# A change to a kernel

A Trainium2 kernel in raw Bass. Each change is traced through the code before it is run; then its result is given, and at the end why.

## The inputs

The reference program's inputs, by name, type and shape:

~~~text
x: float32 [32, 32, 128]
cond_64: float32 [32, 64]
fside_16xSxS_0: float32 [16, 32, 32]
mask_BxS_bk0: bool [32, 32]
mask_BxS_bf1: bool [32, 32]
L0_cond_wt: float32 [8, 128]
L0_cond_wg: float32 [8, 64]
L0_cond_w_gate: float32 [8, 128, 64]
L0_cond_w_up: float32 [8, 128, 64]
L0_cond_w_down: float32 [8, 64, 128]
L0_cond_sw_gate: float32 [128, 128]
L0_cond_sw_up: float32 [128, 128]
L0_cond_sw_down: float32 [128, 128]
L0_ffn_w_gate: float32 [128, 8]
L0_ffn_b_gate: float32 [8]
L0_ffn_W1: float32 [8, 128, 512]
L0_ffn_b1: float32 [8, 512]
L0_ffn_W2: float32 [8, 512, 128]
L0_ffn_b2: float32 [8, 128]
L1_cond_g_in: float32 [128]
L1_cond_null_attn_bias: float32 [16]
L1_cond_Wq: float32 [128, 1024]
L1_cond_Wkv: float32 [128, 128]
L1_cond_Wo: float32 [1024, 128]
L1_cond_g_out: float32 [128]
L1_ffn_gate_w: float32 [8, 128]
L1_ffn_w1: float32 [512, 8, 128]
L1_ffn_b1: float32 [8, 512]
L1_ffn_w2: float32 [128, 8, 512]
L1_ffn_b2: float32 [8, 128]
L2_cond_g_norm: float32 [128]
L2_cond_Wq: float32 [128, 1024]
L2_cond_Wkv: float32 [128, 128]
L2_cond_q_scale: float32 [64]
L2_cond_k_scale: float32 [64]
L2_cond_null_attn_bias: float32 [16]
L2_cond_w0: float32 [1, 128]
L2_cond_b0: float32 [128]
L2_cond_g0: float32 [128]
L2_cond_w1: float32 [128, 128]
L2_cond_b1: float32 [128]
L2_cond_g1: float32 [128]
L2_cond_w2: float32 [128, 16]
L2_cond_b2: float32 [16]
L2_cond_Wout: float32 [1024, 128]
L2_cond_g_out: float32 [128]
L2_ffn_ln1_w: float32 [128]
L2_ffn_ln1_b: float32 [128]
L2_ffn_ln2_w: float32 [128]
L2_ffn_ln2_b: float32 [128]
L2_ffn_w_qkv: float32 [128, 384]
L2_ffn_b_qkv: float32 [384]
L2_ffn_w_o: float32 [128, 128]
L2_ffn_b_o: float32 [128]
L2_ffn_w_gate: float32 [128, 8]
L2_ffn_w1: float32 [8, 128, 512]
L2_ffn_b1: float32 [8, 512]
L2_ffn_w2: float32 [8, 512, 128]
L2_ffn_b2: float32 [8, 128]
L3_cond_wt: float32 [8, 128]
L3_cond_wg: float32 [8, 64]
L3_cond_w_gate: float32 [8, 128, 64]
L3_cond_w_up: float32 [8, 128, 64]
L3_cond_w_down: float32 [8, 64, 128]
L3_cond_sw_gate: float32 [128, 128]
L3_cond_sw_up: float32 [128, 128]
L3_cond_sw_down: float32 [128, 128]
L3_ffn_router_w: float32 [8, 128]
L3_ffn_gate_w: float32 [8, 128, 256]
L3_ffn_gate_b: float32 [8, 256]
L3_ffn_up_w: float32 [8, 128, 256]
L3_ffn_up_b: float32 [8, 256]
L3_ffn_down_w: float32 [8, 256, 128]
L3_ffn_down_b: float32 [8, 128]
~~~

## The kernel

This version passes the check below. Parts that the changes do not touch are left out, as marked.

~~~python
from contextlib import ExitStack
import numpy as np
import concourse.bass as bass
from concourse import mybir
ALU = mybir.AluOpType
ACT = mybir.ActivationFunctionType
F32 = mybir.dt.float32
F16 = mybir.dt.float16
U8 = mybir.dt.uint8
U32 = mybir.dt.uint32
AX_X = mybir.AxisListType.X
P = 128
BATCH = 32
SEQ = 32
TOK = BATCH * SEQ
TILES = TOK // P
HALF = 512
# ... lines 18 to 20 left out
KEYS = SEQ + 1
LN_EPS = 1e-5
FFN_KINDS = {
    0: dict(gated=False, chunks=4, func=ACT.Relu),
    1: dict(gated=False, chunks=4, func=ACT.Gelu_apprx_tanh),
    2: dict(gated=False, chunks=4, func=ACT.Gelu_apprx_tanh),
    3: dict(gated=True, chunks=2, func=ACT.Silu),
}
ROUTERS = {
    "cond0": dict(keep=2, norm=True, eps=1e-20, scale=0.5),
    "ffn0": dict(keep=1, norm=False, eps=0.0, scale=1.0),
    "ffn1": dict(keep=2, norm=False, eps=0.0, scale=1.0),
    "ffn2": dict(keep=2, norm=True, eps=0.0, scale=1.0),
    "cond3": dict(keep=2, norm=True, eps=1e-20, scale=0.5),
    "ffn3": dict(keep=2, norm=True, eps=1e-9, scale=1.0),
}
STAGES = ["cond0", "ffn0", "res0", "pre1", "att1", "post1", "ffn1", "res1", "pre2", "att2", "post2",
          "ln1", "self2", "ln2", "ffn2", "res2", "cond3", "ffn3", "res3"]
def expert_cols(kind):
    c = kind["chunks"]
    n_up = 2 if kind["gated"] else 1
    weights = n_up * c * P + c * P
    return weights, weights + 1 + n_up * c
COND_CHUNKS = 5
# ... lines 45 to 55 stand in the diff
        ("cond0_wg", 8), ("cond3_wg", 8), ("condT", BATCH), ("ffn0_brow", 8), ("ones_row", P),
        ("pre1_g", 1), ("post1_g", 1), ("pre2_g", 1), ("post2_g", 1), ("ln1_g", 1), ("ln1_b", 1), ("ln2_g", 1),
        ("ln2_b", 1), ("nk1", 1), ("nv1", 1), ("nv2", 1), ("qs2", 1), ("ks2", 1),
        ("bq", 1), ("bk", 1), ("bo", 1), ("relw1", P), ("relw2", 16), ("relb2", 1),
    ]:
# ... lines 61 to 64 left out
ROWS = {}
def _row_layout():
    at = 0
    for name, n in [("relw0", P), ("relb0", P), ("relg0", P), ("relb1", P), ("relg1", P), ("nvrow", 64), ("bv", P)]:
# ... lines 69 to 71 left out
N_ROWS = _row_layout()
N_ATT = TOK + P + 64 + 8 * P
Q_ORDER = [(half, g2, h4) for half in range(2) for g2 in range(2) for h4 in range(4)]
Q_BANKS = (3, 5, 6)
N_SELF = 3 * P + 4 * P
class Chain:
# ... lines 78 to 82 left out
    def wait(self):
        self.eng.wait_ge(self.sem, self.n)
    def step(self, ins):
        self.done(ins)
        self.wait()
# ... lines 88 to 95 left out
def splits_at(kind, k, first=False, last=False):
# ... lines 97 to 104 left out
def interleave(st):
    if FFN_KINDS[int(st[3])]["gated"]:
        return dict(mask=0, weights=0, copy=1, transpose=2, spread=3, pieces=4)
    return dict(mask=0, weights=1, copy=4, transpose=4, spread=6, pieces=2)
# ... lines 109 to 113 left out
def signals_of(st):
    if family(st) == "moe":
# ... lines 116 to 121 left out
        return dict(logits=1, lg_sb=1, ex=1, w16=1, wT=1, wTsb=1, spread=wide, spread_sb=wide, split=1,
                    w_dma0=16 * n, w_dma1=16 * second, w_hi0=2 * n, w_hi1=2 * second, w_split0=2 * n,
                    w_split1=2 * second,
                    gate=steps if cond or gated else 0, up=steps, act=steps, hid=steps, down=steps, wtd=outs, acc=outs,
                    rep=1 if cond else 0, weighed=steps - 2 if cond else 0,
# ... lines 127 to 135 stand in the diff
    def __init__(self, sems, before, out):
        self.sems, self.before = dict(sems, out=out), dict(before, out=0)
    def __getitem__(self, name):
        return self.sems[name]
    def at(self, name, n):
        return self.sems[name], n + self.before[name]
def build_program(nc, dram, out, stages=None):
    stages = STAGES if stages is None else stages
    with ExitStack() as ctx:
# ... lines 145 to 149 left out
        rows = sb("rows", [P, N_ROWS])
# ... lines 151 to 155 left out
        keep_mask = sb("keep_mask", [P, BATCH * KEYS])
# ... lines 157 to 172 left out
        big = sb("big", [P, 8 * TOK])
        q2 = sb("q2", [P, 4 * TOK])
# ... lines 175 to 177 left out
        vself = oT[:, 8 * 512:16 * 512]
        bm = sb("bm", [P, TILES * 16 * KEYS])
# ... lines 180 to 190 left out
        rq = sb("rq", [P, BATCH * 4])
# ... lines 192 to 200 left out
        psum = ctx.enter_context(nc.psum_tensor("psum", [P, 8, HALF], F32))
        def sm(name, lo=0, n=None, p=P):
            at, width = SMALL[name]
            n = width - lo if n is None else n
            return small[0:p, at + lo:at + lo + n]
        def rw(name, p=P):
            at, width = ROWS[name]
            return rows[0:p, at:at + width]
        ident = sm("ident")
# ... lines 210 to 215 left out
        for st in stages:
            stage_out = sem(f"{st}_out")
            if st[:3] == "res":
                S[st] = Signals({}, {}, stage_out)
                continue
            fam = family(st)
            if fam not in shared:
                shared[fam] = {n: sem(f"{fam}_{n}") for n in signals_of(st)}
                count[fam] = {n: AHEAD if n in AHEAD_OF else 0 for n in signals_of(st)}
            S[st] = Signals(shared[fam], count[fam], stage_out)
            mine = {n: 0 if st == "att1" and n in ("sq", "ssq", "k_sb", "q2", "ss", "rq") else k
                    for n, k in signals_of(st).items()}
            count[fam] = {n: count[fam][n] + k for n, k in mine.items()}
        dve_chain, act_chain, pool_chain = sem("dve_chain"), sem("act_chain"), sem("pool_chain")
        rel_s = {n: sem(f"rel_{n}") for n in ("h0", "t0", "t0s", "m1", "h1", "t1", "t1s", "m2", "sb", "sq", "si")}
        use_rel = "att2" in stages
        prev = {}
        before = None
        for st in stages:
# ... lines 235 to 237 left out
        for st in stages:
# ... lines 239 to 256 left out
        at = resid
        for st in stages:
# ... lines 259 to 284 left out
        def _(sp):
# ... lines 286 to 290 left out
            sp.dma_start(rows[:, :], dram["rows"].broadcast_to([P, N_ROWS])).then_inc(c_rows, 16)
# ... lines 292 to 300 left out
            if first_att:
                sp.dma_start(att_w[:, :], dram[f"{first_att}_w"])\
                    .then_inc(c_attw1 if first_att == "att1" else c_attw2, 16)
# ... lines 304 to 333 left out
        def _(pool):
            chain = Chain(pool, pool_chain)
            if "moe" in shared:
                for n in AHEAD_OF:
                    pool.sem_inc(shared["moe"][n], AHEAD)
            def attention_masks(layer):
                s = S[f"att{layer}"]
                if layer == 2 and "att1" in stages:
                    pool.memset(kbd[:, :], 0.0).then_inc(s["zeroed"], 1)
                else:
                    chain.step(pool.memset(vbd[:, :], 0.0))
                    pool.memset(kbd[:, :], 0.0).then_inc(s["zeroed"], 1)
# ... lines 346 to 349 left out
                if layer == 2:
                    pool.wait_ge(c_relr, 64)
                    if "att1" in stages:
                        pool.wait_ge(*S["att1"].at("biased", 2 * TILES))
# ... lines 354 to 357 left out
                keys = mask_f[:, :].rearrange("p (b k) -> p b k", k=KEYS)
                chain.step(pool.memset(mask_f[:, :], 0.0))
                src = mask_u8[:, (layer - 1) * TOK:layer * TOK].rearrange("p (b k) -> p b k", k=SEQ)
                chain.step(pool.tensor_scalar(keys[:, :, 0:SEQ], src, -1.0, -MASKED, ALU.add, ALU.mult))
                chain.step(pool.tensor_tensor(brow[:, layer - 1, :, :], brow[:, layer - 1, :, :],
                                              sm("causal").rearrange("p (g k) -> p g k", k=KEYS), ALU.add))
                for t in range(TILES):
                    for g2 in range(2):
                        b = brow[:, layer - 1, 2 * g2:2 * g2 + 2, :].unsqueeze(1).broadcast_to([P, 4, 2, KEYS])
                        m = keys[:, 4 * t:4 * t + 4, :].unsqueeze(2).broadcast_to([P, 4, 2, KEYS])
                        o = bm[:, (2 * t + g2) * 8 * KEYS:(2 * t + g2 + 1) * 8 * KEYS]
                        pool.tensor_tensor(o.rearrange("p (b q k) -> p b q k", b=4, q=2), b, m, ALU.add)\
# ... lines 370 to 384 stand in the diff
                        s3 = s_sb[:, (t + 1) % 3, :].rearrange("p (a k) -> p a k", k=KEYS)
                        pool.tensor_tensor(s3, s3, red[:, 0, (t + 1) % 2, :].unsqueeze(2).broadcast_to([P, 16, KEYS]),
                                           ALU.subtract).then_inc(s["sub"], 1)
                    if t < 0:
                        continue
                    pool.wait_ge(*s.at("rsum", t + 1))
                    if t >= 2:
                        pool.wait_ge(*s.at("pt", t - 1))
                    for g2 in range(2):
                        o = p_sb[:, t % 2, g2 * 256:(g2 + 1) * 256].rearrange("p (q b k) -> p b q k", q=2, b=4)
                        e = s_sb[:, t % 3, g2 * 8 * KEYS:(g2 + 1) * 8 * KEYS].rearrange("p (b q k) -> p b q k", b=4, q=2)
                        w = red[:, 1, t % 2, 8 * g2:8 * g2 + 8].rearrange("p (b q) -> p b q", b=4).unsqueeze(3)\
                            .broadcast_to([P, 4, 2, SEQ])
                        pool.tensor_tensor(o, e[:, :, :, 0:SEQ], w, ALU.mult).then_inc(s["p"], 1)
            def self_attention(st):
                s = S[st]
                for t in range(TILES):
                    pool.wait_ge(*s.at("rsum", t + 1))
                    if t >= 2:
                        pool.wait_ge(*s.at("pt", t - 1))
# ... lines 405 to 408 left out
                    pool.tensor_tensor(o, e, w, ALU.mult).then_inc(s["p"], 1)
# ... lines 410 to 459 left out
            for st in stages:
# ... lines 461 to 463 left out
                if st == "self2":
                    s = S[st]
                    if "att2" in stages:
                        pool.wait_ge(*S["att2"].at("wo", 2))
                    chain.step(pool.memset(q2[:, :], 0.0))
                    pool.memset(vself, 0.0).then_inc(s["zeroed"], 1)
# ... lines 470 to 475 left out
        def _(pe):
            mm = pe.matmul
# ... lines 478 to 503 left out
            def spread(st, first, n):
# ... lines 505 to 508 left out
                for k in range(first, first + n):
# ... lines 510 to 512 left out
                    mm(psum[:, 6 + k % 2, :], sel16[:, (off + e) * P:(off + e + 1) * P],
                       wT16[:, half * HALF:(half + 1) * HALF], start=True, stop=True).then_inc(s["spread"], 1)
# ... lines 515 to 596 left out
            def layer_norm(st):
# ... lines 598 to 603 left out
                for t in (0, 4, 1, 5, 2, 6, 3, 7):
                    pe.wait_ge(*s.at("norm" if t < 4 else "norm_act", t % 4 + 1))
                    last = pe.transpose(psum[:, 2 + t // 4, (t % 4) * P:(t % 4 + 1) * P], tok[:, t, :], ident)
                    if t % 4 == 3:
                        last.then_inc(s["back"], 1)
            def attention(st):
                s = S[st]
                layer = int(st[3])
                src = SRC[st]
                pe.wait_ge(c_attw1 if layer == 1 else c_attw2, 16)
                Wq, Wk, Wv = att_w[:, 0:TOK], att_w[:, TOK:TOK + P], att_w[:, TOK + P:TOK + P + 64]
                Wo = att_w[:, TOK + P + 64:].rearrange("p (c n) -> p c n", c=8)
                for half in range(2):
                    mm(psum[:, half, :], Wk, src[:, half * HALF:(half + 1) * HALF], start=True, stop=True)\
                        .then_inc(s["k"], 1)
                for t in range(TILES):
                    last = mm(psum[:, 2, t * 64:(t + 1) * 64], src[:, t * P:(t + 1) * P], Wv, start=True, stop=True)
                last.then_inc(s["v"], 1)
                def key_norms():
                    pe.wait_ge(*s.at("sq", 1))
                    for k in range(3):
# ... lines 625 to 641 stand in the diff
                        pe.wait_ge(*s.at("q_sb", k - 2))
                    mm(psum[:, Q_BANKS[k % 3], :], Wq[:, c * P:(c + 1) * P], src[:, half * HALF:(half + 1) * HALF],
# ... lines 644 to 652 stand in the diff
                def scores(t):
                    if t >= 2:
                        pe.wait_ge(*s.at("biased", 2 * t - 2))
                    for g2 in range(2):
                        bank = (0, 1, 2, 5)[2 * (t % 2) + g2]
                        for b in range(4):
                            n = 4 * t + b
                            last = mm(psum[:, bank, b * 66:(b + 1) * 66],
                                      big[:, (g2 * BATCH + n) * P:(g2 * BATCH + n + 1) * P],
                                      kbd[:, n * 66:(n + 1) * 66], start=True, stop=True)
                    last.then_inc(s["sc"], 1)
                def transposes(t):
                    pe.wait_ge(*s.at("p", 2 * t + 2))
                    if t >= 2:
                        pe.wait_ge(*s.at("pt_sb", t - 1))
                    for g in range(4):
                        last = pe.transpose(psum[:, 6 + t % 2, g * P:(g + 1) * P], p_sb[:, t % 2, g * P:(g + 1) * P],
                                            ident)
                    last.then_inc(s["pt"], 1)
                def contexts(t):
                    pe.wait_ge(*s.at("pt_sb", t + 1))
                    if t >= 1:
                        pe.wait_ge(*s.at("o", 4 * t))
                    for bp in range(2):
                        v0 = t * 256 + bp * P
                        mm(psum[:, 3 + bp, :], vbd[:, v0:v0 + P], pT[:, t % 2, :], start=True, stop=True)\
                            .then_inc(s["pv"], 1)
                o = oT[:, :].rearrange("p (n c i) -> p c n i", c=8, i=SEQ)
                def project(half, pairs):
                    for c in pairs:
                        last = mm(psum[:, half, :], Wo[:, c, :], o[:, c, 16 * half:16 * half + 16, :],
                                  start=c == 0, stop=c == 7)
                    if c == 7:
# ... lines 686 to 694 stand in the diff
                    if t < TILES:
                        transposes(t)
                    if t >= 1:
                        contexts(t - 1)
                    if t == 6:
# ... lines 700 to 704 left out
            def self_attention(st):
# ... lines 706 to 708 left out
                for half in range(2):
                    for k in range(2):
                        mm(psum[:, 2 * k + half, :], self_w[:, k * P:(k + 1) * P], src[:, half * HALF:(half + 1) * HALF],
                           start=True, stop=True).then_inc(s["qkv"], 1)
                for t in range(TILES):
                    last = mm(psum[:, 4 + t // 4, (t % 4) * P:(t % 4 + 1) * P], src[:, t * P:(t + 1) * P],
                              self_w[:, 2 * P:3 * P], start=True, stop=True)
                last.then_inc(s["qkv"], 1)
                pe.wait_ge(*s.at("q_sb", 1))
                pe.wait_ge(*s.at("k_sb", 1))
                km = q2[:, :].rearrange("p (g t) -> p g t", g=4)
                def scores(t):
                    if t >= 2:
                        pe.wait_ge(*s.at("sub", t - 1))
                    for b in range(4):
                        n = 4 * t + b
                        last = mm(psum[:, t % 2, b * P:(b + 1) * P], big[:, n * P:(n + 1) * P],
                                  km[:, :, n * SEQ:(n + 1) * SEQ], start=True, stop=True)
                    last.then_inc(s["sc"], 1)
                def transposes(t):
                    pe.wait_ge(*s.at("p", t + 1))
                    if t >= 2:
                        pe.wait_ge(*s.at("pt_sb", t - 1))
                    for g in range(4):
                        last = pe.transpose(psum[:, 2 + t % 2, g * P:(g + 1) * P], p_sb[:, t % 2, g * P:(g + 1) * P],
                                            ident)
                    last.then_inc(s["pt"], 1)
# ... lines 736 to 742 stand in the diff
                        v0 = (t * 4 + g) * P
                        last = mm(psum[:, 4 + t % 2, g * P:(g + 1) * P], pT[:, t % 2, g * P:(g + 1) * P],
                                  vself[:, v0:v0 + P], start=True, stop=True)
                    last.then_inc(s["pv"], 1)
                def context_transpose(t):
# ... lines 748 to 750 left out
                    pe.transpose(psum[:, 6 + t % 2, 0:P], tok[:, t, :], ident).then_inc(s["ct"], 1)
# ... lines 752 to 764 left out
                for b in range(4):
# ... lines 766 to 769 left out
                    last.then_inc(s["wo"], 1)
            def relative_bias():
                pe.wait_ge(rel_s["h0"], 1)
                pe.transpose(psum[:, 0, 0:63], rel[0:63, 0, :], sm("ident", 0, 63, 63)).then_inc(rel_s["t0"], 1)
                pe.wait_ge(rel_s["t0s"], 1)
                mm(psum[0:63, 1, 0:P], rel[:, 1, 0:63], sm("relw1"), start=True, stop=True).then_inc(rel_s["m1"], 1)
                pe.wait_ge(rel_s["h1"], 1)
                pe.transpose(psum[:, 2, 0:63], rel[0:63, 2, :], sm("ident", 0, 63, 63)).then_inc(rel_s["t1"], 1)
# ... lines 778 to 806 left out
        def _(dve):
# ... lines 808 to 811 left out
            def router_top(st):
# ... lines 813 to 817 left out
                chain.wait()
                tt(r8(2), r8(0), r8(1)[:, :, 0:1].broadcast_to([P, 8, 8]), ALU.subtract).then_inc(s["lg_sb"], 1)
            def router_mask(st):
# ... lines 821 to 823 left out
                chain.wait()
                chain.step(dve.tensor_copy(rt[:, 6, :], rt_idx[:, :]))
                iota = sm("iota").unsqueeze(1).broadcast_to([P, 8, 8])
# ... lines 827 to 830 left out
                chain.wait()
            def router_weights(st):
                s, r = S[st], ROUTERS[st]
                ex, m0, em = r8(7), r8(3), r8(5)
                dve.wait_ge(*s.at("ex", 1))
# ... lines 836 to 854 left out
            def ffn(st):
# ... lines 856 to 868 left out
                def product(i, k):
# ... lines 870 to 874 left out
                    stt(h32[:, r, :], psum[:, 2 * (k % 2) + 1, :], ub, gate32[:, k % 2, :],
                        ALU.add, ALU.mult).then_inc(s["prod"], 1)
# ... lines 877 to 881 left out
                def weigh(i, y):
# ... lines 883 to 886 left out
                    stt(wtd[:, half, :], psum[:, 4 + half, :], w_bias[:, slot * 12:slot * 12 + 1], w,
                        ALU.add, ALU.mult).then_inc(s["wtd"], 1)
# ... lines 889 to 926 left out
                dve.sem_inc(s["out"], 1)
            def cond_input(st):
                s = S[st]
                dve.tensor_copy(nxt[0:64, :].rearrange("p (b i) -> p b i", i=SEQ),
                                sm("condT", p=64).unsqueeze(2).broadcast_to([64, BATCH, SEQ])).then_inc(s["rep"], 1)
                split_input(st)
            def cond(st, prepared):
# ... lines 934 to 937 left out
                for k in range(2 * COND_CHUNKS + 2):
                    if k < 2 * COND_CHUNKS:
# ... lines 940 to 946 left out
                        stt(h32[:, r, :], psum[:, 2 * (k % 2) + 1, :], 1.0 / WSCALE, h32[:, r, :],
                            ALU.mult, ALU.mult).then_inc(s["prod"], 1)
# ... lines 949 to 957 left out
            def layer_norm(st):
# ... lines 959 to 963 left out
                chain.wait()
# ... lines 965 to 967 left out
                chain.wait()
                dve.sem_inc(s["stats"], 1)
                dve.wait_ge(*s.at("sq", 1))
                chain.step(dve.reciprocal(rstd[:, :], sq8[:, :]))
                stt(nmr[:, :], mv[:, :, 0], -1.0, rstd[:, :], ALU.mult, ALU.mult).then_inc(s["inv"], 1)
                for t in range(TILES // 2):
                    ts(tok[:, t, :], psum[:, t // 4, (t % 4) * P:(t % 4 + 1) * P], mv[:, t, 0:1], rstd[:, t:t + 1],
                       ALU.subtract, ALU.mult).then_inc(s["norm"], 1)
# ... lines 976 to 979 left out
            def attention(st):
                s = S[st]
                layer = int(st[3])
                kv = kbd[:, :].rearrange("p (b q k) -> p b q k", q=2, k=KEYS)
                nk = sm("nk1")
                dve.wait_ge(*s.at("zeroed", 1))
                dve.wait_ge(*s.at("k", 2))
                if layer == 1:
# ... lines 988 to 994 left out
                    chain.wait()
                    dve.sem_inc(s["kk"], 1)
                else:
# ... lines 998 to 1002 left out
                    chain.step(dve.tensor_copy(k33[:, :, SEQ], nk.broadcast_to([P, BATCH])))
                    tt(oT[:, 2 * TOK:2 * TOK + BATCH * KEYS], flat, flat, ALU.mult).then_inc(s["sq"], 1)
                    dve.wait_ge(*s.at("k_sb", 1))
                    nrm = oT[:, 4 * TOK:4 * TOK + BATCH * KEYS]
                    chain.step(ts(nrm, nrm, 1e-12, None, ALU.max))
                    chain.step(dve.reciprocal(nrm, nrm))
                    chain.step(tt(flat, flat, nrm, ALU.mult))
                    chain.step(ts(flat, flat, sm("qs2"), sm("ks2"), ALU.mult, ALU.mult))
# ... lines 1011 to 1013 left out
                    chain.wait()
                    dve.sem_inc(s["kk"], 1)
                dve.wait_ge(*s.at("v", 1))
                vb = vbd[:, :].rearrange("p (t b d) -> p t b d", b=4, d=64)
                for b in range(4):
                    r = slice(32 * b, 32 * b + 32)
                    chain.done(tt(vb[r, :, b, :], psum[r, 2, :].rearrange("p (t d) -> p t d", d=64),
                                  rw("nvrow")[r, :].unsqueeze(1).broadcast_to([32, TILES, 64]), ALU.subtract))
# ... lines 1022 to 1027 stand in the diff
                    chain.step(ts(r, r, 1e-12, None, ALU.max))
                    chain.step(dve.reciprocal(r, r))
                    chain.step(ts(r, r, 8.0, None, ALU.mult))
                dve.wait_ge(*s.at("bm", 2 * TILES))
                for t in range(-1, TILES):
                    if t + 1 < TILES:
                        n = t + 1
                        if layer == 2 and n % 4 == 0:
                            query_scales(n // 4)
                        dve.wait_ge(*s.at("sc", n + 1))
                        if n >= 3:
                            dve.wait_ge(*s.at("p", 2 * (n - 3) + 2))
                        for g2 in range(2):
                            sl = s_sb[:, n % 3, g2 * 8 * KEYS:(g2 + 1) * 8 * KEYS]
                            table = bm[:, (2 * n + g2) * 8 * KEYS:(2 * n + g2 + 1) * 8 * KEYS]
                            src = psum[:, (0, 1, 2, 5)[2 * (n % 2) + g2], 0:8 * KEYS]
                            if layer == 2:
                                w = rqv[:, g2, 4 * n:4 * n + 4, :].rearrange("p b q -> p (b q)").unsqueeze(2)\
                                    .broadcast_to([P, 8, KEYS])
                                chain.step(tt(sl.rearrange("p (a k) -> p a k", k=KEYS),
                                              src.rearrange("p (a k) -> p a k", k=KEYS), w, ALU.mult))
# ... lines 1049 to 1051 left out
                        s3 = s_sb[:, n % 3, :].rearrange("p (a k) -> p a k", k=KEYS)
                        dve.reduce_max(red[:, 0, n % 2, :], s3, AX_X).then_inc(s["rowmax"], 1)
                    if 0 <= t < TILES:
                        dve.wait_ge(*s.at("ex", t + 1))
                        if t >= 2:
                            dve.wait_ge(*s.at("p", 2 * (t - 2) + 2))
                        s3 = s_sb[:, t % 3, :].rearrange("p (a k) -> p a k", k=KEYS)
                        total = red[:, 1, t % 2, :]
                        chain.step(dve.reduce_sum(total, s3, AX_X))
                        dve.reciprocal(total, total).then_inc(s["rsum"], 1)
# ... lines 1062 to 1087 stand in the diff
                        dve.wait_ge(*s.at("sc", n + 1))
                        if n >= 3:
                            dve.wait_ge(*s.at("p", n - 2))
                        s3 = s_sb[:, n % 3, 0:512].rearrange("p (a k) -> p a k", k=SEQ)
                        src = psum[:, n % 2, :].rearrange("p (a k) -> p a k", k=SEQ)
# ... lines 1093 to 1098 stand in the diff
                            dve.wait_ge(*s.at("p", t - 1))
                        s3 = s_sb[:, t % 3, 0:512].rearrange("p (a k) -> p a k", k=SEQ)
                        total = red[:, 1, t % 2, :]
                        chain.step(dve.reduce_sum(total, s3, AX_X))
                        dve.reciprocal(total, total).then_inc(s["rsum"], 1)
                    if t >= 1:
                        m = t - 1
                        dve.wait_ge(*s.at("pv", m + 1))
# ... lines 1107 to 1110 left out
                        chain.wait()
                        dve.sem_inc(s["c"], 1)
                x = keep[:, :].rearrange("p (t b i) -> p t b i", b=4, i=SEQ)
                for b in range(4):
                    dve.wait_ge(*s.at("wo", b + 1))
                    stt(x[:, :, b, :], psum[:, b, 0:256].rearrange("p (t i) -> p t i", i=SEQ), sm("bo"),
                        x[:, :, b, :], ALU.add, ALU.add).then_inc(s["out"], 1)
            def relative_layer(k):
# ... lines 1119 to 1128 left out
                dve.sem_inc(rel_s["sq"], 1)
                dve.wait_ge(rel_s["sq"], 2 * k + 2)
                chain.step(dve.reciprocal(r0, q))
                chain.step(ts(a, a, m[:, 0:1], r0, ALU.subtract, ALU.mult))
                tt(a, a, rw(g_name, n), ALU.mult).then_inc(rel_s["si"], 1)
# ... lines 1134 to 1167 left out
        def _(act):
            chain = Chain(act, act_chain)
            fn = act.activation
            def preload(func):
                chain.step(fn(table_probe[:, :], sm("eps"), func))
            def router(st):
# ... lines 1174 to 1176 left out
                fn(rt[:, 7, :], rt[:, 2, :], ACT.Exp).then_inc(s["ex"], 1)
# ... lines 1178 to 1214 left out
            def ffn(st):
# ... lines 1216 to 1231 left out
                def high_of_product(i, k):
# ... lines 1233 to 1235 left out
                    fn(h_hi[:, r, :], h32[:, r, :], ACT.Copy, scale=1.0 / WSCALE).then_inc(s["high"], 1)
# ... lines 1237 to 1269 left out
            def cond(st):
                s = S[st]
                router(st)
                for k in range(2 * COND_CHUNKS + 2):
# ... lines 1274 to 1281 left out
                    if k >= 2:
# ... lines 1283 to 1289 left out
                        fn(h_hi[:, j % RING, :], h32[:, j % RING, :], ACT.Copy).then_inc(s["high"], 1)
                for half in range(2):
                    act.wait_ge(*s.at("down", 2 * COND_CHUNKS - 1 + half))
                    fn(DST[st][:, half * HALF:(half + 1) * HALF], psum[:, 4 + half, :], ACT.Copy,
                       scale=1.0 / WSCALE).then_inc(s["out"], 1)
            def layer_norm(st):
                s = S[st]
                preload(ACT.Sqrt)
                act.wait_ge(*s.at("stats", 1))
                fn(sq8[:, :], mv[:, :, 1], ACT.Sqrt, bias=sm("eps")).then_inc(s["sq"], 1)
                act.wait_ge(*s.at("inv", 1))
                for t in range(TILES // 2, TILES):
                    fn(tok[:, t, :], psum[:, t // 4, (t % 4) * P:(t % 4 + 1) * P], ACT.Identity,
                       bias=nmr[:, t:t + 1], scale=rstd[:, t:t + 1]).then_inc(s["norm_act"], 1)
                act.wait_ge(*s.at("back", 1))
                kw = dict(bias=sm(f"{st}_b")) if st[:2] == "ln" else {}
                fn(DST[st][:, 0:HALF], psum[:, 2, :], ACT.Identity, scale=sm(f"{st}_g"), **kw).then_inc(s["out"], 1)
            def attention(st):
                s = S[st]
# ... lines 1309 to 1320 stand in the diff
                    if layer == 2 and k == 6:
                        act.wait_ge(*s.at("ssq", 1))
                        for n in range(3):
                            chain.done(fn(oT[:, 4 * TOK + n * 352:4 * TOK + (n + 1) * 352],
                                          psum[:, (0, 1, 7)[n], 0:352], ACT.Sqrt))
                        chain.wait()
                        act.sem_inc(s["k_sb"], 1)
                if layer == 2:
# ... lines 1329 to 1331 left out
                for t in range(-1, TILES + 1):
                    if t + 1 < TILES:
                        act.wait_ge(*s.at("sub", t + 2))
                        e = s_sb[:, (t + 1) % 3, :]
                        fn(e, e, ACT.Exp).then_inc(s["ex"], 1)
                    if 0 <= t < TILES:
                        act.wait_ge(*s.at("pt", t + 1))
                        if t >= 2:
                            act.wait_ge(*s.at("pv", 2 * t - 2))
                        fn(pT[:, t % 2, :], psum[:, 6 + t % 2, :], ACT.Copy).then_inc(s["pt_sb"], 1)
                    if t >= 1:
                        act.wait_ge(*s.at("pv", 2 * t))
                        o = oT[:, :].rearrange("p (t m b g x) -> p t m b g x", t=TILES, m=2, b=2, g=2)
                        for b in range(2):
                            for par in range(2):
                                r, to = slice(64 * b, 64 * b + 64), slice(64 * par, 64 * par + 64)
                                src = psum[r, 3:5, :].rearrange("p m (g q x) -> p m g q x", g=2, q=2)[:, :, :, par, :]
                                fn(o[to, t - 1, :, b, :, :], src, ACT.Identity, bias=sm("nv1")[r, :])\
                                    .then_inc(s["o"], 1)
                for half in range(2):
                    act.wait_ge(*s.at("wo", half + 1))
                    fn(DST[st][:, half * HALF:(half + 1) * HALF], psum[:, half, :], ACT.Copy).then_inc(s["out"], 1)
                if layer == 1 and "att2" in stages:
                    act.wait_ge(*s.at("wo", 2))
                    act.dma_start(att_w[:, :], dram["att2_w"]).then_inc(c_attw2, 16)
            def self_attention(st):
# ... lines 1358 to 1365 stand in the diff
                                      bias=sm("bk")[r, :]))
                chain.wait()
                act.sem_inc(s["k_sb"], 1)
                preload(ACT.Exp)
                for t in range(-1, TILES + 2):
                    if t + 1 < TILES:
                        act.wait_ge(*s.at("sub", t + 2))
                        e = s_sb[:, (t + 1) % 3, 0:512]
                        fn(e, e, ACT.Exp, scale=float(8.0 ** -0.5)).then_inc(s["ex"], 1)
                    if 0 <= t < TILES:
                        act.wait_ge(*s.at("pt", t + 1))
                        if t >= 2:
                            act.wait_ge(*s.at("pv", t - 1))
                        fn(pT[:, t % 2, :], psum[:, 2 + t % 2, :], ACT.Copy).then_inc(s["pt_sb"], 1)
                    if t >= 2:
                        m = t - 2
                        act.wait_ge(*s.at("ct", m + 1))
                        fn(oT[:, m * P:(m + 1) * P], psum[:, 6 + m % 2, 0:P], ACT.Copy).then_inc(s["ct_sb"], 1)
            def relative_layer(k):
                n = 63
                preload(ACT.Sqrt)
                act.wait_ge(rel_s["sq"], 2 * k + 1)
                fn(sq8[0:n, 0:1], mv[0:n, 0, 1:2], ACT.Sqrt, bias=sm("eps", p=n)).then_inc(rel_s["sq"], 1)
                preload(ACT.Silu)
                act.wait_ge(rel_s["si"], k + 1)
                fn(rel[0:n, 2 * k, :], rel[0:n, 4, :], ACT.Silu).then_inc(rel_s["h1" if k else "h0"], 1)
            def relative_table():
                act.wait_ge(rel_s["m2"], 1)
                for part in range(2):
                    fn(relT[:, part * HALF:(part + 1) * HALF], psum[0:16, 3 + part, :], ACT.Identity,
                       bias=sm("relb2", p=16)).then_inc(rel_s["sb"], 1)
            def first_split(st, k):
                if st[:4] == "cond":
# ... lines 1399 to 1401 left out
                    fn(w_hi[:, lo:hi], w_stage[:, lo:hi], ACT.Copy).then_inc(S[st]["w_hi0"], 1)
# ... lines 1403 to 1431 left out
                else:
                    layer_norm(st)
def constants():
    c = {}
    c["ident"] = np.eye(P)
# ... lines 1437 to 1443 stand in the diff
    causal[:, :, 0:SEQ] = np.where(future, MASKED, 0.0)[:, None, :]
    c["causal"] = causal.reshape(P, 4 * KEYS)
    pos = np.zeros((P, 1))
    pos[0:63, 0] = 31.0 - np.arange(63)
    c["posm"] = pos
    c["ones_row"] = np.ones((P, P))
    return c
def lay_out(i):
    f = np.float32
    def a(name):
        return np.asarray(i[name])
    def col(v):
        return v.reshape(-1, 1)
    def full(v, n=1):
        v = v.reshape(-1, n) if v.ndim == 1 else v
        o = np.zeros((P, v.shape[1]), f)
# ... lines 1460 to 1463 left out
    twice = lambda v: col(np.concatenate([v, v]))
    for layer in (0, 3):
# ... lines 1466 to 1486 left out
    for name, (at, n) in SMALL.items():
# ... lines 1488 to 1490 left out
    rows = np.concatenate([r[n] for n in ROWS]).reshape(1, N_ROWS)
# ... lines 1492 to 1503 left out
    for layer in (1, 2):
        brow[:, :, layer - 1, :, SEQ] = a(f"L{layer}_cond_null_attn_bias")[hh][:, None, :]
    d["brow"] = brow.reshape(P, 2 * 4 * KEYS)
    for layer in (0, 3):
# ... lines 1508 to 1520 left out
        return np.concatenate(parts, axis=2)
# ... lines 1522 to 1527 left out
    for layer, wo in ((1, "Wo"), (2, "Wout")):
# ... lines 1529 to 1533 left out
    wo = a("L2_ffn_w_o").reshape(4, 4, 8, P).transpose(0, 2, 1, 3).reshape(32, 4 * P)
# ... lines 1535 to 1550 left out
~~~

## The check

Each version is built for the chip and then run in the instruction-level simulator with its race detector on. The run must end, and the outputs must be finite and agree with the reference within bounds. A version can fail by a data race, a semaphore race, a deadlock, NaN or inf, wrong values, a read of memory that it has not written, or a refusal by the build. The simulator fills memory that was never written with NaN and refuses most reads of bytes that still belong to an earlier tile.

## Change 1, to the kernel above

~~~diff
--- before.py
+++ after.py
@@ -45,11 +45,12 @@
 COND_COLS = COND_CHUNKS * 3 * P
 COND_PARTS = [(0, 2 * 3 * P), (2 * 3 * P, COND_COLS)]
 COND_SPREAD = {3: (0, 3), 4: (3, 3), 5: (6, 2)}
+HEADSEL = 3 * SEQ + 2
 SMALL = {}
 def _small_layout():
     at = 0
     for name, n in [
-        ("ident", P), ("iota", 8), ("eps", 1), ("headmask", 4), ("ones_pair", 2), ("ones_block", P), ("causal", 4 * KEYS),
+        ("ident", P), ("iota", 8), ("eps", 1), ("headmask", 4), ("headsel", HEADSEL + P), ("ones_block", P), ("causal", 4 * KEYS),
         ("posm", 1),
         ("cond0_router", 8), ("cond3_router", 8), ("ffn0_router", 8), ("ffn1_router", 8),
         ("ffn2_router", 8), ("ffn3_router", 8),
@@ -127,9 +128,9 @@
                     prod=steps if cond or gated else 0, high=steps if cond or gated else 0)
     if family(st) == "att":
         return dict(q=16, q_sb=16, k=2, kk=1, v=1, v_sb=1, sc=8, biased=16, rowmax=8, sub=8, ex=8, rsum=8, p=16,
-                    pt=8, pt_sb=8, pv=16, o=32, wo=2, zeroed=1, bm=16, sq=1, ssq=1, k_sb=1, q2=16, ss=4, rq=2)
+                    pt=8, pt_sb=8, pv=16, o=32, wo=2, zeroed=1, bm=16, sq=1, ssq=1, k_sb=1, q2=16, ss=16, ss_rows=2, rq=2)
     if family(st) == "self":
-        return dict(zeroed=1, qkv=5, q_sb=1, k_sb=1, v_sb=1, sc=8, sub=8, ex=8, rsum=8, p=8, pt=8, pt_sb=8, pv=8, c=8,
+        return dict(zeroed=1, qkv=5, q_sb=1, k_sb=1, v_sb=2, sc=8, sub=8, ex=8, rsum=8, p=8, pt=8, pt_sb=8, pv=8, c=8,
                     ct=8, ct_sb=8, wo=4)
     return dict(tr=2, stats=1, sq=1, inv=1, norm=4, norm_act=4, back=2)
 class Signals:
@@ -370,15 +371,6 @@
                             .then_inc(s["bm"], 1)
             def attention(st):
                 s = S[st]
-                if st == "att2":
-                    slots = q2[:, :].rearrange("p (s b h i) -> p s h b i", s=2, h=4, i=SEQ)
-                    queries = big[:, :].rearrange("p (g b h i) -> p g h b i", g=2, h=4, i=SEQ)
-                    for k, (half, g2, h4) in enumerate(Q_ORDER):
-                        pool.wait_ge(*s.at("q_sb", k + 1))
-                        if k >= 8 and k % 4 == 0:
-                            pool.wait_ge(*s.at("ss", k // 4 - 1))
-                        q = queries[:, g2, h4, 16 * half:16 * half + 16, :]
-                        pool.tensor_tensor(slots[:, (k // 4) % 2, h4, :, :], q, q, ALU.mult).then_inc(s["q2"], 1)
                 for t in range(-1, TILES):
                     if t + 1 < TILES:
                         pool.wait_ge(*s.at("rowmax", t + 2))
@@ -625,17 +617,14 @@
                         last = mm(psum[:, (0, 1, 7)[k], 0:352], sm("ones_block"), k_square[:, k * 352:(k + 1) * 352],
                                   start=True, stop=True)
                     last.then_inc(s["ssq"], 1)
-                def query_norms(group, first, n):
-                    half, g2 = group // 2, group % 2
-                    if first == 0:
-                        pe.wait_ge(*s.at("q2", 4 * group + 4))
+                def query_norm(k):
+                    half, g2, h4 = Q_ORDER[k]
+                    pe.wait_ge(*s.at("q2", k + 1))
+                    if k == 8:
                         pe.wait_ge(*s.at("k_sb", 1))
-                    for b in range(16 * half + first, 16 * half + first + n):
-                        at, slot = (g2 * BATCH + b) * 2, (group % 2) * 16 + b % 16
-                        last = mm(psum[:, (4, 7)[half], at:at + 2], q2[:, slot * P:(slot + 1) * P], sm("ones_pair"), start=True,
-                                  stop=True)
-                    if first + n == 16:
-                        last.then_inc(s["ss"], 1)
+                    window = sm("headsel", HEADSEL - (SEQ * h4 + 2 * g2), P)
+                    mm(psum[:, (4, 7)[half], :], window, q2[:, (k % 4) * HALF:(k % 4 + 1) * HALF],
+                       start=k % 8 == 0, stop=k % 8 == 7).then_inc(s["ss"], 1)
                 for k, (half, g2, h4) in enumerate(Q_ORDER):
                     c = 4 * g2 + h4
                     if k >= 3:
@@ -644,9 +633,11 @@
                        start=True, stop=True).then_inc(s["q"], 1)
                     if layer == 2 and k == 4:
                         key_norms()
-                    if layer == 2 and k >= 6:
-                        group, quarter = divmod(k - 6, 4)
-                        query_norms(group, 4 * quarter, 4)
+                    if layer == 2 and k >= 2:
+                        query_norm(k - 2)
+                if layer == 2:
+                    query_norm(14)
+                    query_norm(15)
                 pe.wait_ge(*s.at("q_sb", 16))
                 pe.wait_ge(*s.at("kk", 1))
                 pe.wait_ge(*s.at("v_sb", 1))
@@ -686,9 +677,6 @@
                         last.then_inc(s["wo"], 1)
                 scores(0)
                 scores(1)
-                if layer == 2:
-                    query_norms(2, 8, 8)
-                    query_norms(3, 0, 16)
                 for t in range(TILES + 1):
                     if t + 2 < TILES:
                         scores(t + 2)
@@ -736,7 +724,7 @@
                 def contexts(t):
                     pe.wait_ge(*s.at("pt_sb", t + 1))
                     if t == 0:
-                        pe.wait_ge(*s.at("v_sb", 1))
+                        pe.wait_ge(*s.at("v_sb", 2))
                     if t >= 2:
                         pe.wait_ge(*s.at("c", t - 1))
                     for g in range(4):
@@ -1022,6 +1010,11 @@
                 chain.wait()
                 dve.sem_inc(s["v_sb"], 1)
                 rqv = rq[:, :].rearrange("p (g b q) -> p g b q", g=2, q=2)
+                if layer == 2:
+                    for half in range(2):
+                        dve.wait_ge(*s.at("ss", 8 * half + 8))
+                        dve.transpose(q2[:, (4 + half) * HALF:(5 + half) * HALF], psum[:, (4, 7)[half], :])\
+                            .then_inc(s["ss_rows"], 1)
                 def query_scales(half):
                     dve.wait_ge(*s.at("rq", half + 1))
                     r = rq[:, :].rearrange("p (g h x) -> p g h x", g=2, h=2)[:, :, half, :]
@@ -1062,26 +1055,27 @@
             def self_attention(st):
                 s = S[st]
                 qm = big[:, 0:4 * TOK].rearrange("p (b h i) -> p h b i", h=4, i=SEQ)
-                dve.wait_ge(*s.at("qkv", 4))
                 for half in range(2):
+                    dve.wait_ge(*s.at("qkv", 2 * half + 1))
                     for h in range(4):
                         chain.done(ts(qm[:, h, 16 * half:16 * half + 16, :],
                                       psum[:, half, :].rearrange("p (b i) -> p b i", i=SEQ), sm("bq"), sm("headmask", h, 1),
                                       ALU.add, ALU.mult))
                 chain.wait()
                 dve.sem_inc(s["q_sb"], 1)
-                dve.wait_ge(*s.at("qkv", 5))
-                dve.wait_ge(*s.at("zeroed", 1))
-                vb = vself.rearrange("p (t g b d) -> p t g b d", g=4, b=4, d=32)
-                bv = rw("bv").rearrange("p (g d) -> p g d", g=4)
-                for half in range(2):
+                def values(half):
+                    if half == 0:
+                        dve.wait_ge(*s.at("qkv", 5))
+                        dve.wait_ge(*s.at("zeroed", 1))
+                    vb = vself.rearrange("p (t g b d) -> p t g b d", g=4, b=4, d=32)
+                    bv = rw("bv").rearrange("p (g d) -> p g d", g=4)
                     for b in range(4):
                         r = slice(32 * b, 32 * b + 32)
                         src = psum[r, 4 + half, :].rearrange("p (t g d) -> p t g d", g=4, d=32)
                         chain.done(tt(vb[r, 4 * half:4 * half + 4, :, b, :], src,
                                       bv[r, :, :].unsqueeze(1).broadcast_to([32, 4, 4, 32]), ALU.add))
-                chain.wait()
-                dve.sem_inc(s["v_sb"], 1)
+                    chain.wait()
+                    dve.sem_inc(s["v_sb"], 1)
                 for t in range(-1, TILES + 1):
                     if t + 1 < TILES:
                         n = t + 1
@@ -1093,6 +1087,10 @@
                         chain.step(dve.reduce_max(red[:, 0, n % 2, :], src, AX_X))
                         tt(s3, src, red[:, 0, n % 2, :].unsqueeze(2).broadcast_to([P, 16, SEQ]), ALU.subtract)\
                             .then_inc(s["sub"], 1)
+                    if t == 0:
+                        values(0)
+                    if t == 1:
+                        values(1)
                     if 0 <= t < TILES:
                         dve.wait_ge(*s.at("ex", t + 1))
                         if t >= 2:
@@ -1309,12 +1307,17 @@
                 layer = int(st[3])
                 q = big[:, :].rearrange("p (g b h i) -> p g h b i", g=2, h=4, i=SEQ)
                 def query_roots(half):
-                    act.wait_ge(*s.at("ss", 2 * half + 2))
-                    r = rq[:, :].rearrange("p (g h x) -> p g h x", g=2, h=2)[:, :, half, :]
-                    b = psum[:, (4, 7)[half], 0:128].rearrange("p (g h x) -> p g h x", g=2, h=2)[:, :, half, :]
-                    fn(r, b, ACT.Sqrt).then_inc(s["rq"], 1)
+                    act.wait_ge(*s.at("ss_rows", half + 1))
+                    r = rq[:, :].rearrange("p (g b q) -> p g q b", g=2, q=2)[:, :, :, 16 * half:16 * half + 16]
+                    rows = q2[:, (4 + half) * HALF:(5 + half) * HALF].rearrange("p (b x) -> p x b", x=SEQ)
+                    fn(r, rows[:, 0:4, :].rearrange("p (g q) b -> p g q b", g=2), ACT.Sqrt).then_inc(s["rq"], 1)
                 for k, (half, g2, h4) in enumerate(Q_ORDER):
                     act.wait_ge(*s.at("q", k + 1))
+                    if layer == 2:
+                        if k >= 4:
+                            act.wait_ge(*s.at("ss", k - 3))
+                        fn(q2[:, (k % 4) * HALF:(k % 4 + 1) * HALF], psum[:, Q_BANKS[k % 3], :], ACT.Square)\
+                            .then_inc(s["q2"], 1)
                     fn(q[:, g2, h4, 16 * half:16 * half + 16, :],
                        psum[:, Q_BANKS[k % 3], :].rearrange("p (b i) -> p b i", i=SEQ), ACT.Copy,
                        scale=0.125 if layer == 1 else 1.0).then_inc(s["q_sb"], 1)
@@ -1358,8 +1361,8 @@
                 s = S[st]
                 km = q2[:, :].rearrange("p (g t) -> p g t", g=4)
                 act.wait_ge(*s.at("zeroed", 1))
-                act.wait_ge(*s.at("qkv", 4))
                 for half in range(2):
+                    act.wait_ge(*s.at("qkv", 2 * half + 2))
                     for g in range(4):
                         r = slice(32 * g, 32 * g + 32)
                         chain.done(fn(km[r, g, half * HALF:(half + 1) * HALF], psum[r, 2 + half, :], ACT.Identity,
@@ -1437,7 +1440,7 @@
     c["iota"] = np.tile(np.arange(8.0), (P, 1))
     c["eps"] = np.full((P, 1), LN_EPS)
     c["headmask"] = ((np.arange(P)[:, None] % 32) // 8 == np.arange(4)[None, :])
-    c["ones_pair"] = (np.arange(P)[:, None] // 64 == np.arange(2)[None, :])
+    c["headsel"] = np.arange(HEADSEL + P)[None, :] == HEADSEL + np.arange(P)[:, None] // 64
     c["ones_block"] = (np.arange(P)[:, None] // 64 == np.arange(P)[None, :] // 64)
     future = np.arange(SEQ)[None, :] > (np.arange(P) % SEQ)[:, None]
     causal = np.zeros((P, 4, KEYS))
~~~

### Trace

1. The hunks in order.
- Constants: `HEADSEL = 98`. Table `ones_pair` (2 columns) becomes `headsel` (226 columns) in `small`.
- `signals_of`: for `att`, `ss` 4 to 16 and new `ss_rows=2`; for `self`, `v_sb` 1 to 2.
- Pool `attention`: the squaring of the queries into `q2` is removed, with its waits on `q_sb` and `ss`.
- PE `query_norm(k)`: one matmul per k into bank 4 or 7, signals `q2`, `ss`, `k_sb`.
- PE q loop: `query_norm(k - 2)`, then 14 and 15 after the loop; the later `query_norms` calls go.
- PE self `contexts`: waits `v_sb` 2.
- DVE attention: two `dve.transpose` from banks 4 and 7 into `q2` columns 2048 to 3071, signal `ss_rows`.
- DVE self: `qkv` waits per half; `values(0)` and `values(1)` inside the loop.
- ACT attention: `query_roots` waits `ss_rows` and reads `q2`; `Square` into `q2` slot k % 4, signal `q2`.
- ACT self: `qkv` wait per half. `constants`: the `headsel` data.

2. Arithmetic of `headsel`. Entry [p, j] is 1 where j = 98 + p//64. The window starts at 98 - (32*h4 + 2*g2), so its column m is 1 where m = 32*h4 + 2*g2 + p//64. For k=0 the start is 98, ending at 226, the table's full width. For k=15 (g2=1, h4=3) the start is 0. Both are in bounds. Over k=0..7 the matmuls fill rows 32*h4 + x with x = 2*g2 + q in 0..3, and add zero elsewhere. `start=k % 8 == 0, stop=k % 8 == 7` makes one group per bank, 512 fp32 columns wide, one whole bank. The PSUM page's rule on two groups in one bank is not touched, since half 0 uses bank 4 and half 1 bank 7.

3. Layout after the transpose. Columns are b*32 + i. The Trainium skill's VectorE page states that the transpose works on independent 32x32 blocks, so partition 32*h4 + x, column b*32 + i goes to partition 32*h4 + i, column b*32 + x. `rearrange("p (b x) -> p x b", x=SEQ)` with `[:, 0:4, :]` split as (g q) then gives [p, g, q, b]. The target is `rq` as (g b q) with b in 16*half..16*half+15, which agrees with `rqv`. The old result had partition h*32 + i from the `big` block order, the same. The source is PSUM and the output SBUF, both fp32, with sizes 128 and 512 divisible by 32. The values are right if the sequence runs.

4. Does the slot rotation in `q2` hold? ACT at k=4 overwrites slot 0 after `s.at("ss", k - 3)`, i.e. 1, which is `query_norm(0)` done. At k=9 it waits `ss` 6, i.e. `query_norm(5)`, the last reader of slot 1. At k=15 it waits 12, `query_norm(11)`, slot 3. PE reads after `q2` k+1. The transposed rows use slots 4 and 5, columns 2048..3071 of 4096, disjoint from 0..2047. This closes.

5. Is there a cycle in the q loop? PE at k issues the projection after `q_sb` k-2, then `query_norm(k-2)`, which waits `q2` k-1. ACT at k-2 needs `q` k-1 and `ss` k-5, both earlier on PE. At k=4 PE runs `key_norms`, waiting `sq` from DVE, and ACT waits `ssq` only at k=6. `query_norm(8)` is issued at PE k=10 and needs `k_sb`, which ACT gives at k=6. No cycle here. Bank 7, written by `key_norms` k=2, is read by ACT `Sqrt` before `k_sb`, and the wait at k == 8 orders the overwrite.

6. Are banks 4 and 7 overwritten while DVE reads them? `contexts(0)` writes banks 3 and 4 after `pt_sb` 1, which comes after `p`, `rsum`, `ex`, `sub` and `rowmax`; the rowmax lies behind `query_scales(0)` and its `rq` wait, itself behind `ss_rows`. `transposes(1)` writes bank 7 after `p` 4, and DVE's earlier transpose is waited on through `rq`/`ss_rows` for half 0. For half 1, ACT would wait `ss_rows` 2 before the second root; if both roots precede ACT's `Exp` work, that orders it. The lines after `if layer == 2:` on ACT are left out, so the exact order there is not printed.

7. The semaphore base of the new name. How are counts offset between `att1` and `att2`? Both share one family's semaphores: `S[st] = Signals(shared[fam], count[fam], stage_out)`, and `at` returns `n + self.before[name]`. After `att1`, the count grows by `mine`, where the value is 0 only for `n in ("sq", "ssq", "k_sb", "q2", "ss", "rq")`. Before the diff these were exactly the names that layer 1 never increments. The diff adds `ss_rows=2` to `signals_of` but leaves this tuple alone.

8. Running it with numbers. `STAGES` contains `att1` before `att2`. At creation of `S["att1"]` the `ss_rows` count is 0. Then `mine["ss_rows"]` is 2, so the count becomes 2, and `S["att2"].before["ss_rows"]` is 2. In `att1`, DVE's transposes sit under `if layer == 2:`, so no increment happens and the semaphore stays at 0. In `att2` DVE increments it twice, to 2. ACT's `act.wait_ge(*s.at("ss_rows", half + 1))` waits for 3 at half 0 and 4 at half 1. The printed lines contain no other increment of `ss_rows`, and `AHEAD_OF` is a `moe` matter: Pool raises only `shared["moe"]`. Value 3 is never reached.

9. Who stalls? ACT stops in `query_roots(0)`, so `rq` is never raised. DVE stops in `query_scales(0)` at `s.at("rq", half + 1)`, Pool waits on `rowmax`, PE on `p` after its scores. Could ACT skip the wait? `query_scales` needs `rq` and only `query_roots` raises it in the printed code, so the wait must be met. For comparison, `ss` and `q2` are in the tuple, so their bases are 0 and steps 4 and 5 stand.

10. Self attention. PE raises `qkv` 1 (bank 0), 2 (bank 2), 3 (bank 1), 4 (bank 3). DVE half 0 waits 1 and half 1 waits 3; ACT waits 2 and 4. Each matches its bank. `v_sb` gets two increments, and `contexts(0)` waits 2 before writing bank 4, while `values(1)` reads bank 5 before DVE's first `pv` wait at t=1. DVE needs `sc` 3 before `values(1)`, so PE must issue `scores(2)` before `contexts(0)`; that loop is left out. The stage is behind `att2` in any case.

11. Operand legality and space. Square on ACT reads PSUM and writes SBUF. DVE's transpose takes one PSUM input. `small` grows by 224 fp32 columns, 896 bytes per partition; the total cannot be formed. One more semaphore is taken in the family.

12. Weighing. The fault of steps 7 and 8 holds on every schedule with both attention stages: a wait for 3 on a semaphore that ends at 2. No race was found before it. The forecast is a hang in `att2`, with ACT waiting for `ss_rows`.

Verdict before the run: it deadlocks (chance of passing: 3 in 100).

### Result

The version deadlocked.

~~~text
DeadlockException: Deadlock detected!
simulate(): machine quiescent with 55 timeline(s) still parked — deadlock:
  core 0 I-2204: parked on SemWait { wait: SyncWait { sync_type: semaphore, id: 158, ant_name: Some("att_biased"), wait_mode: sem_ge_imm, wait_value: Some(18), wait_reg: None }, receive_overhead_ns: 29 }
  core 0 I-4606: parked on SemWait { wait: SyncWait { sync_type: semaphore, id: 177, ant_name: Some("att_rq"), wait_mode: sem_ge_imm, wait_value: Some(1), wait_reg: None }, receive_overhead_ns: 7 }
[cut]
~~~

## Trying a fix

Steps 7 and 8 found it. `att_rq` 1 is DVE in `query_scales(0)`; `att_biased` 18 is PE in `scores(2)`, 2 above layer 1's 16, not on `p` as step 9 said. ACT's `ss_rows` wait is cut. The tuple must list `ss_rows`.

~~~diff
--- before.py
+++ after.py
@@ -225,5 +225,5 @@
                 count[fam] = {n: AHEAD if n in AHEAD_OF else 0 for n in signals_of(st)}
             S[st] = Signals(shared[fam], count[fam], stage_out)
-            mine = {n: 0 if st == "att1" and n in ("sq", "ssq", "k_sb", "q2", "ss", "rq") else k
+            mine = {n: 0 if st == "att1" and n in ("sq", "ssq", "k_sb", "q2", "ss", "ss_rows", "rq") else k
                     for n, k in signals_of(st).items()}
             count[fam] = {n: count[fam][n] + k for n, k in mine.items()}
~~~

With `ss_rows` in the tuple its base in `att2` is 0, so ACT waits for 1 and 2, which the two transposes supply. The patch adds no instruction and no memory. Code that the hang hid now runs: the query roots, the block transpose's layout and `values` inside the self-attention loop. Their printed orders close, with `scores(2)` likely before `contexts(0)`; left-out lines keep some risk. Chance of passing: 90 in 100.

The patched version passed the check.

The pass confirms that the missing name was the fault and shows none behind it in the simulator; the patched version was not run on a chip. The patch cures the fault and gives up no overlap and no part of the change. "The tuple must list `ss_rows`" is too strong: `signals_of` could also give `ss_rows` 0 for `att1`.

## Why change 1 failed

The deciding rule is in the code: since `at` returns `n + self.before[name]`, a base may count only increments that occur. Before the change the tuple in `mine` protected these lines, because it gave 0 to the layer 2 names in `att1`. A chip would hang as well, since the wait has no increment to meet it; the Trainium skill's page on debugging hangs lists unsatisfiable semaphore waits as a cause.

The trace in hindsight. Steps 7 and 8 decided it, and the patched version bears them out.

Step 9 is false in "PE on `p` after its scores": at t=0 the loop issues `scores(2)` before `transposes(0)`, so PE never reached the wait on `p`.

Step 6 (ACT's order around the second root) and step 10 (the self-attention PE loop) rested on left-out lines. The patched version keeps those lines and shows no race or deadlock there in the simulator. Its passing values also bear out the transposed layout of step 3. The space of `small`, which step 11 left open, was settled by the first run already, since that version was built and reached the simulator.

To carry over. Where semaphore counts carry over between stages and a change adds a name or adds, moves or drops an increment, compare what each stage adds to the base with what it really increments, above all for a stage that skips the branch holding the increment.
